# A change to a kernel

A Trainium2 kernel in raw Bass for eight cores. Each change is traced through the code before it is run; then its result is given, and at the end why.

## The inputs

From the reference program:

~~~python
kernel_name = 'mk_prb_d1_jaxref_4096_41db02'
def setup_inputs(seed: int = 0):
    np.random.seed(seed)
    _w = jnp.asarray
    def _L0_attn_setup():
        import math
        import jax, jax.numpy as jnp
        import numpy as np
        IN_F, OUT_F, HID = (4096, 4096, 4096)
        WINDOW, STRIPES = (6, 3)
        def make_sparse_mask(n_in=IN_F, n_out=OUT_F, window=WINDOW, stripes=STRIPES):
            m = np.zeros((n_in, n_out), dtype=np.float32)
            stride = int(math.sqrt(n_in))
            for k in range(stripes):
                ps = stride * k
                for i in range(0, n_in, window):
                    m[ps + i:ps + i + window, i:i + window] = 1.0
            mb = m.astype(bool)
            return jnp.asarray((mb | mb.T).astype(np.float32))
        key = jax.random.key(seed)
        k1, k2, k3, k4 = jax.random.split(key, 4)
        scale = 1.0 / math.sqrt(IN_F)
        x = jax.random.normal(k1, (8, 768, IN_F), dtype=jnp.float32)
        w1 = jax.random.normal(k2, (HID, IN_F), dtype=jnp.float32) * scale
        w2 = jax.random.normal(k3, (OUT_F, HID), dtype=jnp.float32) * scale
        b2 = jax.random.normal(k4, (OUT_F,), dtype=jnp.float32) * scale
        return {'x': x, 'w1': w1, 'w2': w2, 'b2': b2, 'sparse_mask': make_sparse_mask()}
    _L0_attn_in = _L0_attn_setup()
    def _L0_ffn_setup():
        import jax, jax.numpy as jnp
        import numpy as np
        HIDDEN = 4096
        SPARSITY_RATIO = 0.1
        BLOCK_SIZE = max(1, int(HIDDEN * SPARSITY_RATIO * 2))
        def _block_diag_mask(h: int, block_size: int) -> jnp.ndarray:
            idx = jnp.arange(h) // block_size
            return idx[:, None] == idx[None, :]
        key = jax.random.key(seed)
        kx, kw = jax.random.split(key)
        x = jax.random.normal(kx, (8, 2048, HIDDEN), dtype=jnp.float32)
        mask = _block_diag_mask(HIDDEN, BLOCK_SIZE)
        eye = jnp.eye(HIDDEN, dtype=jnp.float32)
        W = eye + 0.1 * jax.random.normal(kw, (HIDDEN, HIDDEN), dtype=jnp.float32)
        W = W * mask.astype(jnp.float32) + eye * (~mask).astype(jnp.float32)
        return {'x': x, 'W': W, 'mask': mask}
    _L0_ffn_in = _L0_ffn_setup()
    _d = {
        "L0_attn_x": _L0_attn_in["x"],
        "L0_attn_w1": _L0_attn_in["w1"],
        "L0_attn_w2": _L0_attn_in["w2"],
        "L0_attn_b2": _L0_attn_in["b2"],
        "L0_attn_sparse_mask": _L0_attn_in["sparse_mask"],
        "L0_ffn_W": _L0_ffn_in["W"],
        "L0_ffn_mask": _L0_ffn_in["mask"],
    }
    _x0 = _d["L0_attn_x"]
    _d["L0_attn_x"] = jax.random.normal(jax.random.fold_in(jax.random.key(seed), 1), (2, 4096, 4096), dtype=_x0.dtype)
    del _x0
    return _d
~~~

## The kernel

This version passes the check below.

~~~python
import numpy as np
import concourse.bass as bass
import concourse.mybir as mybir
from concourse.bass_utils import run_bass_kernel_spmd
from contextlib import ExitStack
F32 = mybir.dt.float32
BF16 = mybir.dt.bfloat16
U8 = mybir.dt.uint8
AF = mybir.ActivationFunctionType
ALU = mybir.AluOpType
AX = mybir.AxisListType
NT = 8192
D = 4096
TS = 512
SC = 32
RC = 64
EPS = 1e-5
NB = 8
EARLY = 6
XS = 8
NQ = 8
NGR = RC // 4
UB = 7
NEGM, EX2E, MSQ, VAR, SD, RSTD, NMR, TOT = 0, 4, 8, 12, 16, 20, 24, 28
def build_program():
    nc = bass.Bass("TRN2", target_bir_lowering=False)
    x_in = nc.dram_tensor("x_in", [RC, 128, D], F32, kind="ExternalInput").ap()
    xres_in = nc.dram_tensor("xres_in", [NT, TS], F32, kind="ExternalInput").ap()
    w1_in = nc.dram_tensor("w1_in", [NB, NQ, 128, 2048], F32, kind="ExternalInput").ap()
    w2_in = nc.dram_tensor("w2_in", [NQ, 128, 2048], F32, kind="ExternalInput").ap()
    b2_in = nc.dram_tensor("b2_in", [128, TS], F32, kind="ExternalInput").ap()
    sm_in = nc.dram_tensor("sm_in", [D, TS], F32, kind="ExternalInput").ap()
    W_in = nc.dram_tensor("W_in", [NQ, 128, 2048], F32, kind="ExternalInput").ap()
    fm_in = nc.dram_tensor("fm_in", [NQ, 128, 2048], U8, kind="ExternalInput").ap()
    perm_in = nc.dram_tensor("perm_in", [128, 128], F32, kind="ExternalInput").ap()
    diag_in = nc.dram_tensor("diag_in", [128, 96], F32, kind="ExternalInput").ap()
    out_t = nc.dram_tensor("out_t", [NT, TS], F32, kind="ExternalOutput").ap()
    with ExitStack() as es:
        E = es.enter_context
        Ab = E(nc.sbuf_tensor("Ab", [128, SC * TS], BF16))
        WmT = E(nc.sbuf_tensor("WmT", [128, SC * TS], BF16))
        w2T = E(nc.sbuf_tensor("w2T", [128, SC * TS], BF16))
        w1r = E(nc.sbuf_tensor("w1r", [128, 8 * 2048], BF16))
        xi = E(nc.sbuf_tensor("xi", [128, 2 * D], BF16))
        aux = E(nc.sbuf_tensor("aux", [128, 6 * TS], F32))
        acc = E(nc.sbuf_tensor("acc", [128, TS], F32))
        csA = E(nc.sbuf_tensor("csA", [128, TS], F32))
        csW = E(nc.sbuf_tensor("csW", [128, TS], F32))
        b2B = E(nc.sbuf_tensor("b2B", [128, TS], F32))
        ta = E(nc.sbuf_tensor("ta", [128, 2 * TS], F32))
        Tq = E(nc.sbuf_tensor("Tq", [128, 1024], F32))
        S = E(nc.sbuf_tensor("S", [128, 1024], F32))
        yb = E(nc.sbuf_tensor("yb", [128, 6 * TS], F32))
        tb = E(nc.sbuf_tensor("tb", [128, 2 * TS], F32))
        tv = E(nc.sbuf_tensor("tv", [128, 2 * TS], F32))
        perm = E(nc.sbuf_tensor("perm", [128, 128], BF16))
        diag = E(nc.sbuf_tensor("diag", [128, 96], F32))
        ones = E(nc.sbuf_tensor("ones", [128, 128], F32))
        onesb = E(nc.sbuf_tensor("onesb", [128, 128], BF16))
        R = E(nc.sbuf_tensor("R", [128, 32], F32))
        Rr = E(nc.sbuf_tensor("Rr", [128, 32], F32))
        R3 = E(nc.sbuf_tensor("R3", [128, 96], BF16))
        Pd = E(nc.sbuf_tensor("Pd", [128, 96], F32))
        stt = E(nc.sbuf_tensor("stt", [128, 3 * 36], F32))
        ps = [E(nc.psum_tensor(f"ps{i}", [128, 512], F32)) for i in range(8)]
        allsems = []
        def sem(name):
            s = E(nc.semaphore("sm_" + name))
            allsems.append(s)
            return s
        c_ld = [sem(f"c_ld{i}") for i in range(3)]
        w2_ld = [sem(f"w2_ld{i}") for i in range(8)]
        w1_ld = [sem(f"w1_ld{i}") for i in range(8)]
        sm_ld = [sem(f"sm_ld{i}") for i in range(6)]
        x_half = sem("x_half")
        x_ld = [sem(f"x_ld{i}") for i in range(XS)]
        W_ld = [sem(f"W_ld{i}") for i in range(3)]
        fm_ld = [sem(f"fm_ld{i}") for i in range(3)]
        xr_ld = [sem(f"xr_ld{i}") for i in range(6)]
        stored = [sem(f"stored{i}") for i in range(6)]
        w1_used = sem("w1_used")
        a_mm = sem("a_mm")
        unit_mm = sem("unit_mm")
        sumw_mm = sem("sumw_mm")
        small_mm = sem("small_mm")
        a_ev = sem("a_ev")
        acc_op = sem("acc_op")
        ones_set = sem("ones_set")
        x_sum = sem("x_sum")
        xsq_read = sem("xsq_read")
        chain = sem("chain")
        r3_set = sem("r3_set")
        var_set = sem("var_set")
        st_set = sem("st_set")
        y_ev = sem("y_ev")
        f_ev = sem("f_ev")
        small_ev = sem("small_ev")
        x_sq = sem("x_sq")
        y_raw = sem("y_raw")
        sumw_ev = sem("sumw_ev")
        sd_set = sem("sd_set")
        prep_a = sem("prep_a")
        prep_b = sem("prep_b")
        prep_v = sem("prep_v")
        gelu_done = sem("gelu_done")
        w_mask = sem("w_mask")
        u_a = sem("u_a")
        u_op = sem("u_op")
        pre_v = sem("pre_v")
        pre_g = sem("pre_g")
        nums = [s.num for s in allsems]
        assert max(nums) - min(nums) + 1 == len(nums), "sems not contiguous"
        nc.gpsimd.sem_clear(range(min(nums), max(nums) + 1))
        nc.all_engine_barrier()
        w2T32 = w2T.ap().rearrange("p (c t) -> p c t", t=TS)
        Ab32 = Ab.ap().rearrange("p (c t) -> p c t", t=TS)
        WmT32 = WmT.ap().rearrange("p (c t) -> p c t", t=TS)
        w1s = w1r.ap().rearrange("p (s d c) -> p s d c", s=8, c=512)
        fms = aux.ap().bitcast(BF16)
        xsq = w1r.ap()[:, 8192:16384].bitcast(F32)
        def xt(j):
            s = j % XS
            if s < 2:
                return xi[:, s * D:(s + 1) * D]
            if s < 4:
                return w1r[:, (s - 2) * D:(s - 1) * D]
            return w2T[:, (s - 4) * D:(s - 3) * D]
        def xc(j, c):
            return xt(j).rearrange("p (h k l) -> p h k l", h=8, l=4)[:, c // 4, :, c % 4]
        def x_count(j):
            return 16 * (j // XS + 1)
        def auxs(k):
            return aux[:, (k % 6) * TS:(k % 6 + 1) * TS]
        def ybs(i):
            return yb[:, (i % 6) * TS:(i % 6 + 1) * TS]
        def two(buf, i):
            return buf[:, (i % 2) * TS:(i % 2 + 1) * TS]
        def st(g, at, n=4):
            return stt[:, (g % 3) * 36 + at:(g % 3) * 36 + at + n]
        def sti(i, at):
            return st(i // 4, at + i % 4, 1)
        pieces = [(b, q) for q in range(8) for b in (0, 1)] + [
            (b, q) for b in range(2, NB) for q in range(8)]
        piece_no = {p: n for n, p in enumerate(pieces)}
        used_at = {n: n + 1 for n in range(64)}
        used_at[14], used_at[13] = 14, 15
        def y_unit(i):
            return i if i < EARLY else 2 * i
        def f_unit(i):
            return EARLY + i if i < EARLY else 2 * i + 1
        def unit_bank(u):
            return ps[u % UB]
        def group_at(i, c):
            for g in range(1, NGR):
                if (i, c) == {1: (6, 6), 2: (10, 4), 3: (13, 28), 4: (17, 16), 5: (20, 28)}.get(g, (4 * g, 20)):
                    return g
            return None
        def group_small(g):
            return 1 + g
        def tensor_program(t):
            def bank_free(u):
                v = u - UB
                if v < 0:
                    t.wait_ge(a_ev, 28 + max(0, u - 3))
                elif v < EARLY:
                    t.wait_ge(y_raw, v + 1)
                elif v < 2 * EARLY:
                    t.wait_ge(f_ev, v - EARLY + 1)
                elif v % 2 == 0:
                    t.wait_ge(y_ev, v // 2 - EARLY + 1)
                else:
                    t.wait_ge(f_ev, v // 2 + 1)
            def y_product(i):
                bank_free(y_unit(i))
                if i == EARLY:
                    t.wait_ge(sumw_ev, 1)
                if i == 0:
                    t.wait_ge(x_half, 16)
                else:
                    t.wait_ge(x_ld[i % XS], x_count(i))
                for c in range(SC):
                    if i == 0 and c == SC // 2:
                        t.wait_ge(x_ld[0], 16)
                    if i == 0 and c >= 28:
                        t.wait_ge(a_ev, c + 1)
                    m = t.matmul(unit_bank(y_unit(i))[:, :], xc(i, c),
                                 Ab32[:, c, :], start=(c == 0), stop=(c == SC - 1))
                m.then_inc(unit_mm, 1)
            def f_product(i):
                bank_free(f_unit(i))
                for c in range(SC):
                    m = t.matmul(unit_bank(f_unit(i))[:, :], xc(i, c),
                                 WmT32[:, c, :], start=(c == 0), stop=(c == SC - 1))
                    if group_at(i, c) is not None:
                        group_product(group_at(i, c))
                m.then_inc(unit_mm, 1)
            def both_products(i):
                bank_free(y_unit(i))
                bank_free(f_unit(i))
                t.wait_ge(x_ld[i % XS], x_count(i))
                for c in range(SC):
                    m = t.matmul(unit_bank(y_unit(i))[:, :], xc(i, c),
                                 Ab32[:, c, :], start=(c == 0), stop=(c == SC - 1))
                    if c == SC - 1:
                        m.then_inc(unit_mm, 1)
                    m = t.matmul(unit_bank(f_unit(i))[:, :], xc(i, c),
                                 WmT32[:, c, :], start=(c == 0), stop=(c == SC - 1))
                    if c == SC - 1:
                        m.then_inc(unit_mm, 1)
                    if group_at(i, c) is not None:
                        group_product(group_at(i, c))
            def w_sum(c):
                if c == 0:
                    bank_free(2 * EARLY)
                m = t.matmul(unit_bank(2 * EARLY)[:, :], onesb[:, :], WmT32[:, c, :],
                             start=(c == 0), stop=(c == SC - 1))
                if c == SC - 1:
                    m.then_inc(sumw_mm, 1)
            def group_product(g):
                t.wait_ge(small_ev, group_small(g))
                t.wait_ge(r3_set, g + 1)
                if g == 0:
                    t.wait_ge(c_ld[2], 16)
                t.matmul(ps[7][:, 0:96], perm[:, :], R3[:, :],
                         start=True, stop=True).then_inc(small_mm, 1)
            for q in range(6):
                for dd in range(4):
                    d = 4 * q + dd
                    for b in (0, 1):
                        n = piece_no[b, q]
                        t.wait_ge(w1_ld[n % 8], 16 * (n // 8 + 1))
                        t.wait_ge(w2_ld[q], 16)
                        for j in range(4):
                            i = t.matmul(ps[b * 4 + j][:, :],
                                         w1s[:, n % 8, dd, j * 128:(j + 1) * 128],
                                         w2T32[:, d, :], start=(d == 0), stop=False)
                        if dd == 3:
                            i.then_inc(w1_used, 1)
            for b in range(NB):
                for q in range(6 if b < 2 else 0, 8):
                    n = piece_no[b, q]
                    t.wait_ge(w1_ld[n % 8], 16 * (n // 8 + 1))
                    t.wait_ge(w2_ld[q], 16)
                    for dd in range(4):
                        d = 4 * q + dd
                        for j in range(4):
                            if d == 0:
                                t.wait_ge(a_ev, 4 * (b - 2) + j + 1)
                            i = t.matmul(ps[(b % 2) * 4 + j][:, :],
                                         w1s[:, n % 8, dd, j * 128:(j + 1) * 128],
                                         w2T32[:, d, :], start=(d == 0), stop=(d == SC - 1))
                            if d == SC - 1:
                                i.then_inc(a_mm, 1)
                            elif dd == 3 and j == 3:
                                i.then_inc(w1_used, 1)
            y_product(0)
            y_product(1)
            t.wait_ge(acc_op, SC)
            t.wait_ge(ones_set, 2)
            t.matmul(ps[7][:, :], ones[:, :], acc[:, :],
                     start=True, stop=True).then_inc(small_mm, 1)
            for i in range(2, EARLY):
                y_product(i)
            for c in range(SC):
                t.wait_ge(w_mask, c + 1)
                w_sum(c)
                for i in range(EARLY):
                    if c == 0:
                        bank_free(f_unit(i))
                    m = t.matmul(unit_bank(f_unit(i))[:, :], xc(i, c),
                                 WmT32[:, c, :], start=(c == 0), stop=(c == SC - 1))
                    if c == SC - 1:
                        m.then_inc(unit_mm, 1)
                if c == 8:
                    group_product(0)
            for i in range(EARLY, RC):
                if 12 <= i < RC - 1:
                    both_products(i)
                else:
                    y_product(i)
                    f_product(i)
        def vector_program(v):
            ops = [0]
            def a_evacuate(k):
                v.wait_ge(a_mm, k + 1)
                v.wait_ge(sm_ld[k % 6], 16 * (k // 6 + 1))
                v.tensor_tensor(Ab32[:, k, :], ps[(k // 4 % 2) * 4 + k % 4][:, :], auxs(k),
                                ALU.mult).then_inc(a_ev, 1)
            def a_accumulate(k):
                v.wait_ge(a_ev, k + 1)
                if k == 0:
                    v.tensor_copy(acc[:, :], Ab32[:, 0, :]).then_inc(acc_op, 1)
                else:
                    v.wait_ge(acc_op, k)
                    v.tensor_tensor(acc[:, :], acc[:, :], Ab32[:, k, :],
                                    ALU.add).then_inc(acc_op, 1)
            def sums(src, dst, read):
                v.tensor_reduce(dst, src.rearrange("p (h k l) -> p k h l", h=8, l=4),
                                AX.XY, ALU.add).then_inc(read, 1)
            def squares_sum(j):
                v.wait_ge(x_sq, j + 1)
                sums(xsq, S[:, 512 + (j % 4) * 128:512 + (j % 4 + 1) * 128], xsq_read)
            def x_sums(j):
                v.wait_ge(x_ld[j % XS], x_count(j))
                if j == 0:
                    v.wait_ge(x_half, 16)
                sums(xt(j), S[:, (j % 4) * 128:(j % 4 + 1) * 128], x_sum)
            def statistics(j):
                squares_sum(j)
                x_sums(j)
            def step(i):
                ops[0] += 1
                i.then_inc(chain, 1)
            def after():
                v.wait_ge(chain, ops[0])
            def group_first(g):
                v.wait_ge(xsq_read, 4 * g + 4)
                v.wait_ge(x_sum, 4 * g + 4)
                step(v.transpose(Tq[:, :], S[:, :]))
                after()
                step(v.tensor_reduce(R[:, :], Tq.ap().rearrange("p (b k) -> p b k", k=32),
                                     AX.X, ALU.add))
                after()
                R8 = R.ap().rearrange("p (b j) -> p b j", j=4)
                Rr8 = Rr.ap().rearrange("p (b j) -> p b j", j=4)
                R38 = R3.ap().rearrange("p (b x j) -> p b x j", x=3, j=4)
                if g >= 1:
                    v.wait_ge(small_mm, group_small(g - 1) + 1)
                step(v.tensor_copy(R38[:, :, 0, :], R8))
                after()
                step(v.tensor_tensor(Rr8, R8, R38[:, :, 0, :], ALU.subtract))
                after()
                step(v.tensor_copy(R38[:, :, 1, :], Rr8))
                after()
                v.tensor_tensor(R38[:, :, 2, :], Rr8, R38[:, :, 1, :],
                                ALU.subtract).then_inc(r3_set, 1)
            def group_moments(g):
                if g == 0:
                    v.wait_ge(c_ld[1], 16)
                v.wait_ge(small_mm, group_small(g) + 1)
                v.tensor_tensor(Pd[:, :], ps[7][:, 0:96], diag[:, :],
                                ALU.mult).then_inc(small_ev, 1)
                v.wait_ge(small_ev, group_small(g) + 1)
                if g >= 3:
                    v.wait_ge(prep_v, 4 * (g - 2))
                    v.wait_ge(prep_b, 4 * (g - 2))
                    v.wait_ge(gelu_done, 4 * (g - 2))
                step(v.tensor_reduce(st(g, TOT, 8), Pd.ap().rearrange("p (b k) -> p b k", k=12),
                                     AX.X, ALU.add))
                after()
                step(v.tensor_scalar(st(g, NEGM), st(g, TOT), -1.0 / D, None, ALU.mult))
                step(v.tensor_scalar(st(g, EX2E), st(g, TOT + 4), 1.0 / D, EPS,
                                     ALU.mult, ALU.add))
                after()
                step(v.tensor_tensor(st(g, MSQ), st(g, NEGM), st(g, NEGM), ALU.mult))
                after()
                v.tensor_tensor(st(g, VAR), st(g, EX2E), st(g, MSQ),
                                ALU.subtract).then_inc(var_set, 1)
            def group_scales(g):
                v.wait_ge(sd_set, g + 1)
                step(v.reciprocal(st(g, RSTD), st(g, SD)))
                after()
                v.tensor_tensor(st(g, NMR), st(g, NEGM), st(g, RSTD),
                                ALU.mult).then_inc(st_set, 1)
            def y_evacuate(i):
                v.wait_ge(unit_mm, y_unit(i) + 1)
                v.wait_ge(u_op, i + 1)
                v.tensor_tensor(ybs(i), unit_bank(y_unit(i))[:, :], ybs(i),
                                ALU.add).then_inc(y_ev, 1)
            def f_evacuate(i):
                v.wait_ge(unit_mm, f_unit(i) + 1)
                v.wait_ge(st_set, i // 4 + 1)
                if i < EARLY:
                    v.wait_ge(xr_ld[i % 6], 16)
                else:
                    v.wait_ge(pre_g, i + 1)
                v.scalar_tensor_tensor(auxs(i), unit_bank(f_unit(i))[:, :], sti(i, RSTD),
                                       auxs(i), ALU.mult, ALU.add).then_inc(f_ev, 1)
            v.memset(ones[:, :], 1.0).then_inc(ones_set, 1)
            v.memset(onesb[:, :], 1.0).then_inc(ones_set, 1)
            for b in range(NB):
                for j in range(4):
                    a_evacuate(4 * b + j)
                for j in range(4):
                    a_accumulate(4 * b + j)
            for j in range(4):
                statistics(j)
            group_first(0)
            statistics(4)
            statistics(5)
            group_moments(0)
            group_scales(0)
            statistics(6)
            statistics(7)
            group_first(1)
            for i in range(4):
                f_evacuate(i)
            group_moments(1)
            group_scales(1)
            f_evacuate(4)
            f_evacuate(5)
            statistics(8)
            statistics(9)
            y_evacuate(6)
            statistics(10)
            f_evacuate(6)
            y_evacuate(7)
            statistics(11)
            f_evacuate(7)
            group_first(2)
            for i in range(8, RC):
                j = i + 4
                if i % 4 == 0:
                    if i > 8:
                        y_evacuate(i - 1)
                    if j < RC:
                        squares_sum(j)
                    if i > 8:
                        f_evacuate(i - 1)
                    group_moments(i // 4)
                    if j < RC:
                        x_sums(j)
                    group_scales(i // 4)
                elif i % 4 == 1:
                    if j < RC:
                        squares_sum(j)
                    y_evacuate(i - 1)
                    if j < RC:
                        x_sums(j)
                    f_evacuate(i - 1)
                else:
                    y_evacuate(i - 1)
                    if j < RC:
                        squares_sum(j)
                    f_evacuate(i - 1)
                    if j < RC:
                        x_sums(j)
                        if j % 4 == 3:
                            group_first(j // 4)
            y_evacuate(RC - 1)
            f_evacuate(RC - 1)
        def scalar_program(s):
            def square(j):
                s.wait_ge(x_ld[j % XS], x_count(j))
                if j == 0:
                    s.wait_ge(x_half, 16)
                    s.wait_ge(a_mm, 32)
                else:
                    s.wait_ge(xsq_read, j)
                s.activation(xsq, xt(j), AF.Square).then_inc(x_sq, 1)
            def raw(i):
                s.wait_ge(unit_mm, i + 1)
                s.activation(ybs(i), unit_bank(i)[:, :], AF.Identity).then_inc(y_raw, 1)
            def root(g):
                s.wait_ge(var_set, g + 1)
                s.activation(st(g, SD), st(g, VAR), AF.Sqrt).then_inc(sd_set, 1)
            def prepare(i):
                prepare_y(i)
                prepare_w(i)
            def prepare_y(i):
                s.wait_ge(st_set, i // 4 + 1)
                if i == 0:
                    s.wait_ge(c_ld[0], 16)
                if i < EARLY:
                    if i >= 2:
                        s.wait_ge(u_a, i - 1)
                    s.activation(two(ta, i), csA[:, :], AF.Identity,
                                 scale=sti(i, NEGM)).then_inc(prep_a, 1)
                else:
                    s.wait_ge(pre_g, i - 5)
                    s.activation(ybs(i), csA[:, :], AF.Identity, scale=sti(i, NEGM))
                if i >= 2:
                    s.wait_ge(u_op, i - 1)
                s.activation(two(tb, i), b2B[:, :], AF.Identity,
                             scale=sti(i, SD)).then_inc(prep_b, 1)
            def prepare_w(i):
                if i == 0:
                    s.wait_ge(sumw_ev, 1)
                if i >= 2:
                    s.wait_ge(pre_v, i - 1)
                s.activation(two(tv, i), csW[:, :], AF.Identity,
                             scale=sti(i, NMR)).then_inc(prep_v, 1)
            def gelu(i):
                if i < EARLY:
                    s.wait_ge(u_op, i + 1)
                else:
                    s.wait_ge(y_ev, i - EARLY + 1)
                s.activation(ybs(i), ybs(i), AF.Gelu, scale=sti(i, RSTD)).then_inc(gelu_done, 1)
            def column_sums_a():
                s.wait_ge(small_mm, 1)
                s.activation(csA[:, :], ps[7][:, :], AF.Identity).then_inc(small_ev, 1)
            def column_sums_w():
                s.wait_ge(sumw_mm, 1)
                s.activation(csW[:, :], unit_bank(2 * EARLY)[:, :],
                             AF.Identity).then_inc(sumw_ev, 1)
            square(0)
            raw(0)
            square(1)
            raw(1)
            column_sums_a()
            square(2)
            raw(2)
            square(3)
            raw(3)
            square(4)
            raw(4)
            raw(5)
            square(5)
            root(0)
            prepare_y(0)
            prepare_y(1)
            square(6)
            square(7)
            column_sums_w()
            root(1)
            gelu(0)
            prepare_w(0)
            prepare_y(2)
            gelu(1)
            prepare_w(1)
            square(8)
            prepare_y(3)
            gelu(2)
            prepare_w(2)
            prepare_y(4)
            gelu(3)
            prepare_w(3)
            square(9)
            prepare_y(5)
            prepare_y(6)
            gelu(4)
            prepare_w(4)
            gelu(5)
            prepare_w(5)
            square(10)
            prepare_y(7)
            prepare_w(6)
            gelu(6)
            square(11)
            prepare_w(7)
            gelu(7)
            square(12)
            for i in range(8, RC):
                if i % 4 == 0:
                    if i > 8:
                        gelu(i - 1)
                    if i + 5 < RC:
                        square(i + 5)
                    root(i // 4)
                    prepare(i)
                    prepare(i + 1)
                else:
                    gelu(i - 1)
                    if i % 4 < 3:
                        prepare(i + 1)
                    if i + 5 < RC:
                        square(i + 5)
            gelu(RC - 1)
        def gpsimd_program(g_):
            def w1_load(n):
                b, q = pieces[n]
                if n >= 8:
                    released(n - 8)
                g_.dma_start(out=w1r[:, (n % 8) * 2048:(n % 8 + 1) * 2048],
                             in_=w1_in[b, q, :, :]
                             ).then_inc(w1_ld[n % 8], 16)
            def released(n):
                b, q = pieces[n]
                if q == 7:
                    g_.wait_ge(a_mm, 4 * (b + 1))
                else:
                    whole = [m for m in range(64) if pieces[m][1] != 7]
                    order = sorted(whole, key=lambda m: used_at[m])
                    g_.wait_ge(w1_used, order.index(n) + 1)
            def x_load(j):
                if j >= XS:
                    g_.wait_ge(unit_mm, f_unit(j - XS) + 1)
                    g_.wait_ge(x_sum, j - XS + 1)
                    g_.wait_ge(x_sq, j - XS + 1)
                elif j >= 4:
                    g_.wait_ge(a_mm, 32)
                elif j >= 2:
                    released(52 + 2 * j)
                    released(53 + 2 * j)
                if j == 0:
                    g_.dma_start(out=xt(0)[:, 0:2048], in_=x_in[0, :, 0:2048]).then_inc(x_half, 16)
                    g_.dma_start(out=xt(0)[:, 2048:D], in_=x_in[0, :, 2048:D]).then_inc(x_ld[0], 16)
                else:
                    g_.dma_start(out=xt(j), in_=x_in[j, :, :]).then_inc(x_ld[j % XS], 16)
            def w_load(q):
                if q < 3:
                    g_.wait_ge(a_ev, 32)
                else:
                    g_.wait_ge(w_mask, 4 * (q - 2))
                g_.dma_start(out=fms[:, (q % 3) * 2048:(q % 3 + 1) * 2048],
                             in_=fm_in[q, :, :]
                             ).then_inc(fm_ld[q % 3], 16)
                g_.dma_start(out=WmT[:, q * 2048:(q + 1) * 2048],
                             in_=W_in[q, :, :]
                             ).then_inc(W_ld[q % 3], 16)
            def mask(q):
                g_.wait_ge(W_ld[q % 3], 16 * (q // 3 + 1))
                g_.wait_ge(fm_ld[q % 3], 16 * (q // 3 + 1))
                for k in range(4):
                    w = WmT32[:, 4 * q + k, :]
                    at = (q % 3) * 2048 + k * 512
                    g_.tensor_tensor(w, w, fms[:, at:at + 512], ALU.mult).then_inc(w_mask, 1)
            def bias(i):
                if i < EARLY:
                    g_.wait_ge(y_raw, i + 1)
                    g_.wait_ge(prep_a, i + 1)
                    g_.tensor_tensor(ybs(i), ybs(i), two(ta, i), ALU.add).then_inc(u_a, 1)
                    g_.wait_ge(u_a, i + 1)
                g_.wait_ge(prep_b, i + 1)
                g_.tensor_tensor(ybs(i), ybs(i), two(tb, i), ALU.add).then_inc(u_op, 1)
            def add_w(i):
                if i < EARLY:
                    g_.wait_ge(f_ev, i + 1)
                else:
                    g_.wait_ge(xr_ld[i % 6], 16 * (i // 6 + 1))
                g_.wait_ge(prep_v, i + 1)
                g_.tensor_tensor(auxs(i), auxs(i), two(tv, i), ALU.add).then_inc(pre_v, 1)
            def add_gelu(i):
                g_.wait_ge(gelu_done, i + 1)
                g_.wait_ge(pre_v, i + 1)
                g_.tensor_tensor(auxs(i), auxs(i), ybs(i), ALU.add).then_inc(pre_g, 1)
            for q in range(8):
                g_.dma_start(out=w2T[:, q * 2048:(q + 1) * 2048],
                             in_=w2_in[q, :, :]).then_inc(w2_ld[q], 16)
                w1_load(2 * q)
                w1_load(2 * q + 1)
            for n in range(16, 64):
                w1_load(n)
            x_load(0)
            g_.dma_start(out=perm[:, :], in_=perm_in[:, :]).then_inc(c_ld[2], 16)
            for j in range(1, 6):
                x_load(j)
            w_load(0)
            w_load(1)
            w_load(2)
            for q in range(NQ):
                mask(q)
                if q + 3 < NQ:
                    w_load(q + 3)
                if q == 0:
                    x_load(6)
                elif q == 2:
                    x_load(7)
            for j in range(8, 8 + EARLY):
                x_load(j)
            bias(0)
            bias(1)
            for i in range(4):
                add_w(i)
                add_gelu(i)
                bias(i + 2)
            bias(6)
            for i in (4, 5):
                add_w(i)
                add_gelu(i)
            bias(7)
            for i in (6, 7):
                add_w(i)
                add_gelu(i)
                x_load(i + 8)
            for i in range(8, RC):
                if i > 8:
                    if i - 1 + XS < RC:
                        x_load(i - 1 + XS)
                    add_gelu(i - 1)
                if i % 4 == 0:
                    bias(i)
                    add_w(i)
                    bias(i + 1)
                    add_w(i + 1)
                elif i % 4 < 3:
                    bias(i + 1)
                    add_w(i + 1)
            add_gelu(RC - 1)
        def sync_program(sy):
            def mask_load(k):
                if k >= 6:
                    sy.wait_ge(a_ev, k - 5)
                sy.dma_start(out=auxs(k), in_=sm_in[k * 128:(k + 1) * 128, :]
                             ).then_inc(sm_ld[k % 6], 16)
            def residual_load(i):
                if i < 6:
                    sy.wait_ge(w_mask, (28, 28, 32, 32, 24, 24)[i])
                else:
                    sy.wait_ge(stored[i % 6], 16 * (i // 6))
                sy.dma_start(out=auxs(i), in_=xres_in[i * 128:(i + 1) * 128, :]
                             ).then_inc(xr_ld[i % 6], 16)
            def store(i):
                if i < EARLY:
                    sy.wait_ge(pre_g, i + 1)
                else:
                    sy.wait_ge(f_ev, i + 1)
                sy.dma_start(out=out_t[i * 128:(i + 1) * 128, :], in_=auxs(i)
                             ).then_inc(stored[i % 6], 16)
            sy.wait_ge(w1_used, 6)
            for k in range(SC):
                mask_load(k)
            sy.dma_start(out=b2B[:, :], in_=b2_in[:, :]).then_inc(c_ld[0], 16)
            sy.dma_start(out=diag[:, :], in_=diag_in[:, :]).then_inc(c_ld[1], 16)
            for i in range(6):
                residual_load(i)
            for i in range(RC):
                store(i)
                if i + 6 < RC:
                    residual_load(i + 6)
            for i in range(6):
                sy.wait_ge(stored[i], 16 * ((RC - 1 - i) // 6 + 1))
        with nc.Block() as block:
            block.tensor(tensor_program)
            block.vector(vector_program)
            block.scalar(scalar_program)
            block.gpsimd(gpsimd_program)
            block.sync(sync_program)
    return nc
def kernel(L0_attn_x, L0_attn_w1, L0_attn_w2, L0_attn_b2, L0_attn_sparse_mask,
           L0_ffn_W, L0_ffn_mask):
    x = np.ascontiguousarray(np.asarray(L0_attn_x, dtype=np.float32)).reshape(NT, D)
    w1 = np.asarray(L0_attn_w1, dtype=np.float32)
    w2 = np.asarray(L0_attn_w2, dtype=np.float32)
    b2 = np.asarray(L0_attn_b2, dtype=np.float32)
    sm = np.asarray(L0_attn_sparse_mask, dtype=np.float32)
    Wf = np.asarray(L0_ffn_W, dtype=np.float32)
    fm = np.asarray(L0_ffn_mask).astype(np.uint8)
    xT = np.ascontiguousarray(x.reshape(RC, 128, 8, 4, 128).transpose(0, 4, 2, 1, 3)
                              ).reshape(RC, 128, D)
    w1T = np.ascontiguousarray(w1.reshape(NQ, 4, 128, NB, 512).transpose(3, 0, 2, 1, 4)
                               ).reshape(NB, NQ, 128, 2048)
    def chunked(rows):
        return np.ascontiguousarray(rows.reshape(TS, NQ, 4, 128).transpose(1, 3, 2, 0)
                                    ).reshape(NQ, 128, 2048)
    p = np.arange(128)
    perm = (p[:, None] % 32 == p[None, :] % 32).astype(np.float32)
    diag = (p[:, None] // 32 == np.arange(96)[None, :] % 4).astype(np.float32)
    nc = build_program()
    in_maps = []
    for c in range(8):
        cs = c * TS
        in_maps.append({
            "x_in": xT,
            "xres_in": np.ascontiguousarray(x[:, cs:cs + TS]),
            "w1_in": w1T,
            "w2_in": chunked(w2[cs:cs + TS, :]),
            "b2_in": np.ascontiguousarray(np.broadcast_to(b2[cs:cs + TS], (128, TS))),
            "sm_in": np.ascontiguousarray(sm[:, cs:cs + TS]),
            "W_in": chunked(Wf[cs:cs + TS, :]),
            "fm_in": chunked(fm[cs:cs + TS, :]),
            "perm_in": perm,
            "diag_in": diag,
        })
    res = run_bass_kernel_spmd(nc, in_maps, core_ids=list(range(8)))
    out = np.concatenate([np.asarray(r["out_t"], dtype=np.float32)
                          for r in res.results], axis=1)
    return out.reshape(2, 4096, 4096)
~~~

## The check

Each version is built for the chip and then run in the instruction-level simulator with its race detector on. The run must end, and the outputs must be finite and agree with the reference within bounds. A version can fail by a data race, a semaphore race, a deadlock, NaN or inf, wrong values, a read of memory that it has not written, or a refusal by the build. The simulator fills memory that was never written with NaN and refuses most reads of bytes that still belong to an earlier tile.

## Change 1, to the kernel above

~~~diff
--- before.py
+++ after.py
@@ -81,7 +81,6 @@
         w1_used = sem("w1_used")
         a_mm = sem("a_mm")
         unit_mm = sem("unit_mm")
-        sumw_mm = sem("sumw_mm")
         small_mm = sem("small_mm")
         a_ev = sem("a_ev")
         acc_op = sem("acc_op")
@@ -97,7 +96,6 @@
         small_ev = sem("small_ev")
         x_sq = sem("x_sq")
         y_raw = sem("y_raw")
-        sumw_ev = sem("sumw_ev")
         sd_set = sem("sd_set")
         prep_a = sem("prep_a")
         prep_b = sem("prep_b")
@@ -156,7 +154,7 @@
                     return g
             return None
         def group_small(g):
-            return 1 + g
+            return 1 if g == 0 else 3 + g
         def tensor_program(t):
             def bank_free(u):
                 v = u - UB
@@ -172,8 +170,6 @@
                     t.wait_ge(f_ev, v // 2 + 1)
             def y_product(i):
                 bank_free(y_unit(i))
-                if i == EARLY:
-                    t.wait_ge(sumw_ev, 1)
                 if i == 0:
                     t.wait_ge(x_half, 16)
                 else:
@@ -209,13 +205,18 @@
                         m.then_inc(unit_mm, 1)
                     if group_at(i, c) is not None:
                         group_product(group_at(i, c))
-            def w_sum(c):
-                if c == 0:
-                    bank_free(2 * EARLY)
-                m = t.matmul(unit_bank(2 * EARLY)[:, :], onesb[:, :], WmT32[:, c, :],
-                             start=(c == 0), stop=(c == SC - 1))
-                if c == SC - 1:
-                    m.then_inc(sumw_mm, 1)
+            def w_sums():
+                t.wait_ge(small_ev, 2)
+                for c in range(SC):
+                    at = 32 * (c % 4)
+                    m = t.matmul(ps[7][at:at + 32, :], onesb[:, at:at + 32],
+                                 WmT32[:, c, :], start=(c < 4), stop=(c >= SC - 4),
+                                 tile_position=(0, at))
+                m.then_inc(small_mm, 1)
+            def w_total():
+                t.wait_ge(small_ev, 3)
+                t.matmul(ps[7][:, :], ones[:, :], csW[:, :],
+                         start=True, stop=True).then_inc(small_mm, 1)
             def group_product(g):
                 t.wait_ge(small_ev, group_small(g))
                 t.wait_ge(r3_set, g + 1)
@@ -263,7 +264,6 @@
                 y_product(i)
             for c in range(SC):
                 t.wait_ge(w_mask, c + 1)
-                w_sum(c)
                 for i in range(EARLY):
                     if c == 0:
                         bank_free(f_unit(i))
@@ -273,11 +273,14 @@
                         m.then_inc(unit_mm, 1)
                 if c == 8:
                     group_product(0)
+            w_sums()
             for i in range(EARLY, RC):
                 if 12 <= i < RC - 1:
                     both_products(i)
                 else:
                     y_product(i)
+                    if i == EARLY:
+                        w_total()
                     f_product(i)
         def vector_program(v):
             ops = [0]
@@ -383,7 +386,9 @@
                     a_evacuate(4 * b + j)
                 for j in range(4):
                     a_accumulate(4 * b + j)
-            for j in range(4):
+            x_sums(0)
+            squares_sum(0)
+            for j in range(1, 4):
                 statistics(j)
             group_first(0)
             statistics(4)
@@ -475,7 +480,7 @@
                              scale=sti(i, SD)).then_inc(prep_b, 1)
             def prepare_w(i):
                 if i == 0:
-                    s.wait_ge(sumw_ev, 1)
+                    s.wait_ge(small_ev, 4)
                 if i >= 2:
                     s.wait_ge(pre_v, i - 1)
                 s.activation(two(tv, i), csW[:, :], AF.Identity,
@@ -490,9 +495,14 @@
                 s.wait_ge(small_mm, 1)
                 s.activation(csA[:, :], ps[7][:, :], AF.Identity).then_inc(small_ev, 1)
             def column_sums_w():
-                s.wait_ge(sumw_mm, 1)
-                s.activation(csW[:, :], unit_bank(2 * EARLY)[:, :],
-                             AF.Identity).then_inc(sumw_ev, 1)
+                s.wait_ge(small_mm, 3)
+                s.activation(csW[:, :], ps[7][:, :], AF.Identity).then_inc(small_ev, 1)
+            def column_sums_w_total():
+                s.wait_ge(small_mm, 4)
+                s.activation(csW[:, :], ps[7][:, :], AF.Identity,
+                             scale=1.0 / 32).then_inc(small_ev, 1)
+            s.wait_ge(ones_set, 1)
+            s.activation(stt[:, 107:108], ones[:, 0:1], AF.Square)
             square(0)
             raw(0)
             square(1)
@@ -506,17 +516,18 @@
             raw(4)
             raw(5)
             square(5)
+            square(6)
             root(0)
             prepare_y(0)
             prepare_y(1)
-            square(6)
             square(7)
             column_sums_w()
-            root(1)
             gelu(0)
-            prepare_w(0)
             prepare_y(2)
             gelu(1)
+            column_sums_w_total()
+            prepare_w(0)
+            root(1)
             prepare_w(1)
             square(8)
             prepare_y(3)
@@ -700,8 +711,9 @@
             sy.wait_ge(w1_used, 6)
             for k in range(SC):
                 mask_load(k)
+            sy.wait_ge(x_ld[2], 16)
+            sy.dma_start(out=diag[:, :], in_=diag_in[:, :]).then_inc(c_ld[1], 16)
             sy.dma_start(out=b2B[:, :], in_=b2_in[:, :]).then_inc(c_ld[0], 16)
-            sy.dma_start(out=diag[:, :], in_=diag_in[:, :]).then_inc(c_ld[1], 16)
             for i in range(6):
                 residual_load(i)
             for i in range(RC):
~~~

### Trace

1. The diff, in order.
 - Semaphores `sumw_mm` and `sumw_ev` go.
 - `group_small(g)` becomes 1 for g=0 and 3+g otherwise.
 - `y_product(EARLY)` loses its `sumw_ev` wait.
 - `w_sum(c)` in bank 5 becomes `w_sums()` in four partition strips of `ps[7]`, plus `w_total()`, which reads `csW`.
 - The PE loop drops `w_sum`, calls `w_sums()` after it, and calls `w_total()` between `y_product(6)` and `f_product(6)`.
 - DVE does `x_sums(0)` before `squares_sum(0)`.
 - ACT: `prepare_w(0)` waits `small_ev` 4; `csW` is evacuated twice; a one-column Square writes `stt[:, 107:108]`; `square(6)`, `root(1)` and `prepare_w(0)` move.
 - SP: a wait on `x_ld[2]` is added, and `diag` goes before `b2B`.

2. Count of `small_mm` on PE: column sum of A 1, group 0 (c=8) 2, `w_sums` 3, `w_total` 4, group 1 at (6,6) 5, group 2 6. `group_moments(g)` waits `group_small(g)+1`: 2, 5, 6, and 18+1=19 for g=15. The last group product is 4+15=19. `group_first(1)` waits 2, and `group_first(2)` waits 5, which is when the earlier R3 has been read. These agree.

3. Count of `small_ev`, which ACT and DVE both raise: csA 1, moments 0 gives 2, csW partial 3, csW total 4, moments 1 gives 5. Could two increments swap? PE waits 1 before group 0, 2 before `w_sums`, 3 before `w_total` and 4 before group 1. Each evacuation waits for the matching `small_mm`, so the chain is serial.

4. Bank 7 contents. Each of c=0..3 has `start=True` on its own strip: at=0, 32, 64, 96. Strip 0 then adds c=4, 8, ..., 28 and strip 3 ends at c=31; each gets 8 chunks. Does a later start clear an earlier strip's bits? The Trainium skill on PSUM says the zero region is the bank times the 32-partition quadrants written, and that groups in different quadrants of a bank are independent. The starts therefore do not touch one another.

5. Legality of the strips. `onesb[:, at:at+32]` is [128,32] bf16, `WmT32[:, c, :]` is [128,512] bf16, and the output is [32,512] fp32, exactly 2 KiB per partition. `tile_position=(0, at)` agrees with operands starting at partition 0 and an output starting at `at`. The TensorE page of the Trainium skill allows 0/32/64/96 and has the column taken from the output's start. All use row position 0 over K=128, so there are no different row tiles in the bank. The builder's handling of the argument when no tile size is given is not visible.

6. Only the c=31 matmul increments `small_mm`. Can ACT read strip 0 early? Matmuls complete in program order on PE by the same page, and one increment on the last tile is called sound. ACT waits 3.

7. Arithmetic. After the first evacuation every row of strip s of `csW` holds quarter sum s. `ones.T @ csW` adds 32 rows per strip, giving 32 times the full sum; `scale=1.0 / 32` restores it. The total lands on all 128 partitions, as `tv` needs. Both operands of `w_total` are fp32, like the `acc` product. PE already waited `ones_set` 2, which covers `ones` and `onesb`.

8. `csW` hazards: the first write raises `small_ev` 3 before PE reads it; the second write waits `small_mm` 4, after that read; `prepare_w(0)` waits `small_ev` 4. Reads before writes are excluded.

9. Removed waits. Unit 12 uses bank 12%7=5. With `w_sum` gone its previous user is unit 5, and `bank_free(12)` gives v=5, `y_raw` 6, raised by `raw(5)`. Unit 13 uses bank 6 after unit 6 and waits `f_ev` 1. The last `w_sum` wait, `w_mask` 32, still stands in the loop before `w_sums`.

10. Does `w_sums` deadlock on `small_ev` 2? DVE must finish statistics 0 to 5 and `c_ld[1]`. ACT reaches `square(5)` after `raw(5)`, needing only `unit_mm` 6, done before the W loop. Moments 0 needs `small_mm` 2, issued at c=8. The `diag` load needs mask loads (`a_ev` up to 26) and `x_ld[2]`; `x_load(2)` waits on w1 releases only. This proceeds.

11. `square(6)` ahead of `root(0)`: it needs `xsq_read` 6, from `squares_sum(5)` before moments 0, and x tile 6, loaded after `mask(0)`. `square(7)` needs `xsq_read` 7, which follows `group_scales(0)`, which needs `root(0)`, already earlier on ACT. No cycle arises.

12. ACT afterwards: `column_sums_w` needs `small_mm` 3. `gelu(0)` needs `u_op` 1: GpSimd does x loads 8 to 13 (`unit_mm` 12, `x_sum` 6, `x_sq` 6), then `bias(0)` using `prepare_y(0)`. `prepare_y(2)` needs `u_a` 1 and `u_op` 1; `gelu(1)` needs `bias(1)`, fed by `prepare_y(1)`. GpSimd then stops in `add_w(0)` for `prep_v` 1. The total needs `y_product(6)`, whose waits (`y_raw` 6, `x_ld[6]`) hold, and `small_ev` 3, already given. `prepare_w(0)` follows and frees GpSimd.

13. `root(1)` needs `var_set` 2. DVE runs statistics 6 and 7 (`x_sq` 8 is given before `column_sums_w`), `group_first(1)`, `f_evacuate(0..3)` and moments 1. `f_product(6)` needs `f_ev` 1, then group 1 needs `small_ev` 4, given by ACT before `root(1)`. None of this needs `prep_v` 2 or `gelu` 2. The wait is satisfiable.

14. `x_sums(0)` first: it waits `x_ld[0]` and `x_half`, writes S[:, 0:128], and is disjoint from the square slot at 512. `group_first(0)` still waits both counts at 4.

15. The Square on `stt` column 107 is 72+35, slot 2's last TOT column, in bounds of 108. It reads `ones` after `ones_set` 1, the first DVE memset. The column is rewritten by moments 2. DVE has by then met many `x_sq` counts from later ACT instructions, and ACT is strict FIFO, so the write precedes. `root` and other readers never read that column first.

16. The SP wait `x_ld[2]` 16: could `x_load(10)`'s increments meet it? That load waits `x_sum` 3 and `x_sq` 3, so `x_load(2)` has fully landed at 16 beforehand. Only `x_load(2)` can carry the value to 16. The SP wait itself does not hold back `x_load(10)`, since that needs `unit_mm` 9 and not moments 0; a detector stricter than value order could object. It is monotone with no clear in the Block, and `x_load(10)` is issued only after `x_load(2)` is known to have landed, so the threshold is not ambiguous.

17. Swapping `diag` and `b2B` is harmless: each has its own semaphore, `c_ld[1]` and `c_ld[0]`, and `prepare_y(0)` and `group_moments(0)` wait on them.

18. No certain fault stands. The riskiest access is the four-strip accumulation in `ps[7]`, closed by `t.wait_ge(small_ev, 2)` before and `s.wait_ge(small_mm, 3)` after. Residual risks are the builder's treatment of `tile_position` and the unpaired `x_ld[2]` wait. The forecast is a pass.

Verdict before the run: it passes the check (chance of passing: 80 in 100).

### Result

The version passed the check. It also gave the right result on a Trainium2 chip.

## Why change 1 passed

A near version deadlocked:

~~~text
DeadlockException: Deadlock detected!
simulate(): machine quiescent with 5 timeline(s) still parked — deadlock:
  Core 0: ACT waits for PL, PL waits for ACT.
  Core 0: ACT is stuck at I-7171 (EventSemaphore, just before kernel.py:493): sm_u_op (Sem177) is 2 and must be >= 3. PL I-8189 (TensorTensor, kernel.py:626) would add 1, but comes 10 instructions after I-8179, where PL is stuck; 61 more instructions would add to it.
  Core 0: PL is stuck at I-8179 (EventSemaphore, just before kernel.py:633): sm_prep_v (Sem173) is 0 and must be >= 1. ACT I-7178 (Activation, kernel.py:486) would add 1, but comes 7 instructions after I-7171, where ACT is stuck; 63 more instructions would add to it.
[cut]
~~~

From that version to this one:

~~~diff
--- before.py
+++ after.py
@@ -521,16 +521,16 @@
             prepare_y(0)
             prepare_y(1)
+            square(7)
+            column_sums_w()
             gelu(0)
             prepare_y(2)
-            square(7)
             gelu(1)
-            prepare_y(3)
-            column_sums_w()
-            gelu(2)
             column_sums_w_total()
+            prepare_w(0)
             root(1)
-            prepare_w(0)
             prepare_w(1)
             square(8)
+            prepare_y(3)
+            gelu(2)
             prepare_w(2)
             prepare_y(4)
~~~

What the near version broke is the order of ACT's early calls against GpSimd's. GpSimd runs `bias(0)`, `bias(1)`, then `add_w(0)`, `add_gelu(0)` and only then `bias(2)`. `add_w(0)` waits for `prep_v` 1, which only `prepare_w(0)` gives. `gelu(2)` waits for `u_op` 3, which only `bias(2)` gives. Both engines issue in program order, so `prepare_w(0)` must precede `gelu(2)` on ACT. This rule comes from the code, and the message confirms it.

The near version issued `gelu(2)`, `column_sums_w_total()`, `root(1)` and then `prepare_w(0)`. ACT stopped at I-7171 with `sm_u_op` 2 of 3, and GpSimd at I-8179 with `sm_prep_v` 0 of 1. The distances fit: `prepare_w(0)`'s activation I-7178 lies 7 instructions after the wait, and the second add of `bias(2)`, I-8189, lies 10 after `add_w(0)`'s wait.

The passing version puts `prepare_w(0)` right after `column_sums_w_total()` and before `gelu(2)`. Everything ahead of it needs at most `u_op` 2, which `bias(1)` supplies. The total itself needs `w_total()` on PE, which follows `y_product(6)` and waits for `small_ev` 3, given by `column_sums_w()` earlier on ACT. The kernel before the change was protected by the same order: `gelu(0)`, then `prepare_w(0)`, well before `gelu(2)`.

The trace in hindsight. The forecast was right. Step 12 decided it: GpSimd "then stops in `add_w(0)` for `prep_v` 1", and `prepare_w(0)` "follows and frees GpSimd". It did not go on to `gelu(2)` and its need for `bias(2)`, the very pair in the near version's message. The recounts of `small_mm` (19 at the last group) and `small_ev` hold. Two doubts rested on unseen behaviour and are settled by the pass: the builder's treatment of `tile_position` (step 5) and the detector's view of the `x_ld[2]` wait (step 16). The chip run also gave the right result with the four strips in `ps[7]`.

To carry over. When calls are reordered on one in-order engine that exchanges semaphores with another, check for each moved wait that the partner's increment does not lie behind a wait whose own increment now comes later on the first engine. Here that meant following `gelu(2)` through `bias(2)` and `add_w(0)` back to `prepare_w(0)`.
